# A change to a kernel

A Trainium2 kernel in raw Bass. Each change is traced through the code before it is run; then its result is given, and at the end why.

## The inputs

The reference program's inputs, by name, type and shape:

~~~text
x: float32 [2, 2048, 512]
ctx_2048: float32 [2, 154, 1024]
L0_attn_Wqkv: float32 [512, 1536]
L0_attn_bqkv: float32 [1536]
L0_attn_Wproj: float32 [512, 512]
L0_attn_bproj: float32 [512]
L0_attn_mapping: int32 [2048]
L0_xattn_Wq: float32 [512, 1024]
L0_xattn_Wkv: float32 [1024, 2048]
L0_xattn_null_kv: float32 [2, 64]
L0_xattn_Wout: float32 [1024, 512]
L0_xattn_ln_scale: float32 [512]
L0_xattn_ln_bias: float32 [512]
L0_ffn_Wr: float32 [512, 8]
L0_ffn_br: float32 [8]
L0_ffn_W1: float32 [8, 512, 512]
L0_ffn_b1: float32 [8, 512]
L0_ffn_W2: float32 [8, 512, 512]
L0_ffn_b2: float32 [8, 512]
~~~

## The kernel

This version passes the check below. Parts that the changes do not touch are left out, as marked.

~~~python
import concourse.bass as bass
from concourse import mybir
from concourse.alu_op_type import AluOpType as ALU
from contextlib import ExitStack
F32 = mybir.dt.float32
F32R = mybir.dt.float32r
BF16 = mybir.dt.bfloat16
I32 = mybir.dt.int32
ACT = mybir.ActivationFunctionType
AX = mybir.AxisListType
P = 128
B, M, D = 2, 2048, 512
T = B * M
NT = T // P
G = 4
NG = NT // G
# ... lines 17 to 22 left out
EPS1 = 1e-5
# ... lines 24 to 34 left out
BURSTS = ((0, 3), (3, 6), (6, 8))
NS = len(BURSTS)
# ... lines 37 to 42 left out
def need(eng, sem, value):
    if not isinstance(value, int) or value > 0:
        eng.wait_ge(sem, value)
# ... lines 46 to 56 left out
def decoder_kernel(nc, x, ctx, wqkv, bqkv, wproj, bproj, mapping, wq2, wkv2, null_kv, wout, ln_scale, ln_bias,
# ... lines 58 to 66 left out
    with ExitStack() as keep:
        def sb(name, shape, dt=F32, stack=keep):
            return stack.enter_context(nc.sbuf_tensor(name, shape, dt))
# ... lines 70 to 73 left out
        def retire(pool):
            assert pool is nc.gpsimd
# ... lines 76 to 78 left out
        banks = keep.enter_context(nc.psum_tensor("bank", [P, 8, 512], F32))
        bank = [banks[:, n, :] for n in range(8)]
# ... lines 81 to 112 left out
        with nc.Block() as block:
            stage_a = ExitStack()
            with stage_a:
# ... lines 116 to 128 left out
                with ExitStack() as st:
# ... lines 130 to 135 left out
                    tail = self_attention(nc, block, sem, retire, lambda *a: sb(*a, stack=st), late, banks, x_rows, x_tiles, x1_tiles, ident, head_mask,
# ... lines 137 to 140 left out
            with ExitStack() as st:
                tail = cross_attention(nc, block, sem, retire, lambda *a: sb(*a, stack=st), lay, tail, banks, x1_tiles, out_tiles, slots_dram, slot_tiles,
# ... lines 143 to 147 left out
def setup(nc, block, sem, sb, bank, x_rows, ctx, wqkv, bqkv, wproj, bproj, mapping, wkv2, null_kv, ln_scale, ln_bias, wr, br,
# ... lines 149 to 220 left out
    def _(sp):
# ... lines 222 to 258 left out
        with nc.allow_non_contiguous_dma(reason="32 bytes of a row"):
# ... lines 260 to 317 left out
    def _(act):
# ... lines 319 to 344 left out
        for n in range(NC):
            split(n + 1)
            for c in range(HB if n < KB else 3):
                act.wait_ge(kv_done, m + 1)
                src = bank[2 + m % 3]
                if n < KB:
                    main, rest = (0, P) if c == 0 else (REM + 1, 0)
                    act.activation(k2[:, :, HB * n + c, main:main + P],
                                   src[:, 0:2 * P].rearrange("p (b k) -> p b k", b=B), ACT.Copy, scale=SCALE2)
                    act.activation(k2[:, :, HB * n + c, rest:rest + REM],
                                   src[:, 2 * P:2 * P + 64].rearrange("p (b k) -> p b k", b=B)[:, :, 0:REM],
                                   ACT.Copy, scale=SCALE2).then_inc(kv_evac, 1)
# ... lines 357 to 368 left out
        for c, place in ((0, LC), (1, REM)):
            act.activation(k2[:, :, c::2, place:place + 1],
                           null_k[:, 0:1].rearrange("p (a b c) -> p a b c", a=1, b=1)
                           .to_broadcast([P, B, KI // 2, 1]), ACT.Copy, scale=SCALE2)
# ... lines 373 to 390 left out
    def _(dve):
# ... lines 392 to 417 left out
        def norm(b):
# ... lines 419 to 427 left out
            dve.tensor_scalar(var_eps[:, :], mv[:, :, 1], EPS1, None, ALU.add).then_inc(xk_eps, 1)
# ... lines 429 to 520 left out
    def _(pe):
# ... lines 522 to 563 left out
        for n in range(NC):
            if n > 0:
                pe.wait_ge(raw_low, n + 1)
            for c in range(HB if n < KB else 3):
                evicted(m)
                for k in range(KC):
# ... lines 570 to 580 left out
                    else:
                        for a in (wc_h, wc_l):
                            last = pe.matmul(bank[2 + m % 3][:, 0:CB], ct_h[:, k, 2 * P:3 * P], a[:, n % 2, k, :],
                                             start=k == 0 and a is wc_h, stop=k == KC - 1 and a is wc_l)
# ... lines 585 to 621 left out
def self_attention(nc, block, sem, retire, sb, late, banks, x_rows, x_tiles, x1_tiles, ident, head_mask, minus_half, bproj_b, wq_h, wq_l,
# ... lines 623 to 644 left out
    names = ("stats_done aggr_done eps_done rstd_done normed "
             "x_turned x_high x_low q_done q_evac k_ready v_ready s_done s_top s_shifted s_exp a_done sum_done "
# ... lines 647 to 655 left out
    s_banks, a_banks = banks[:, 0:4, 0:P], banks[:, 0:4, P:2 * P]
    sum_bank, r_bank, o_bank = banks[:, 4, :], banks[:, 4, :], banks[:, 5, :]
    x_bank, q_bank = ([banks[:, 6, :], banks[:, 7, :]] for _ in range(2))
    def there(i):
        return 0 <= i < NG
    def tiled(n):
        return 0 <= n < NT
    SPLIT_AT = (8, 9, 10, 12, 13, 14, 16, 17)
    e_banks = banks[:, 0:2, :]
    v_bank = [banks[:, 5, :], banks[:, 4, :]]
# ... lines 666 to 673 left out
    def _(sp):
# ... lines 675 to 706 left out
        for t in range(G):
            sp.wait_ge(x1_stored[t], 16 * NG)
    @block.gpsimd
    def _(pool):
# ... lines 711 to 736 left out
        def step(i, t, n):
# ... lines 738 to 741 left out
            if t and i < NG:
# ... lines 743 to 769 left out
        for i in range(NG):
# ... lines 771 to 775 left out
    def _(act):
        def expo(n):
            act.wait_ge(s["s_shifted"], n + 1)
            act.activation(prob[:, n % 2, :], prob[:, n % 2, :], ACT.Exp, scale=SCALE1).then_inc(s["s_exp"], 1)
        def q_copy(i, c):
            act.wait_ge(s["q_done"], KD * i + c + 1)
            if i == NG:
# ... lines 783 to 817 left out
        def step(i, t, n):
            if t == 0:
                xt_copy(i + 1, 0)
                xt_copy(i + 1, 1)
                if tiled(n):
                    expo(n)
# ... lines 824 to 826 left out
            elif i + 1 < NG:
# ... lines 828 to 833 left out
            if t == 3:
                q_copy(i + 1, 5 if i + 1 == NG else 3)
            if t in (0, 1, 2) and tiled(n):
                expo(n + 1)
# ... lines 838 to 843 left out
        def late_keys(c):
            act.wait_ge(late["kv_done"], late["made"] + c + 1)
            act.activation(k1[:, c, NSEG:2 * NSEG, :],
                           banks[:, 2 + (late["made"] + c) % 3, :].rearrange("p (s k) -> p s k", s=NSEG), ACT.Identity,
# ... lines 848 to 868 left out
        for i in range(NG):
# ... lines 870 to 873 left out
        q_copy(NG, 6)
        wo_split(1)
        first_expo(1)
        q_copy(NG, 7)
    @block.vector
    def _(dve):
        def row_stats(m):
# ... lines 881 to 889 left out
            dve.tensor_scalar(var_eps[:, k:k + 1], mv[:, k, 1:2], EPS1, None, ALU.add).then_inc(s["eps_done"], 1)
# ... lines 891 to 895 left out
        def shift(n):
            s3 = s_banks.rearrange("p h (j q) -> p h j q", q=BLK)
# ... lines 898 to 1062 left out
        for i in range(NG):
# ... lines 1064 to 1067 left out
        dve.wait_ge(s["q_done"], KD * NG)
# ... lines 1069 to 1077 left out
    def _(pe):
# ... lines 1079 to 1085 left out
        def queries(i, c, begin=0, end=KD):
            if begin == 0:
                pe.wait_ge(s["x_low"], G * (i + 1))
                need(pe, s["q_evac"], KD * i + c - 1)
                if i == NG:
                    pe.wait_ge(s["w_low"], len(SPLIT_AT))
            for k in range(begin, end):
                last = product(pe, q_bank[c % 2][:, :],
                               [a[:, k, c * P:(c + 1) * P] for a in ((big_h, big_l) if i == NG else (wq_h, wq_l))],
# ... lines 1095 to 1097 left out
        def scores(n, mixed_before):
# ... lines 1099 to 1103 left out
            for j in range(2):
                for c in range(KD):
                    for h in range(4):
                        heads, keys = slice(32 * h, 32 * h + 32), slice(32 * c, 32 * c + 32)
                        last = pe.matmul(s_banks[keys, h, BLK * j:BLK * (j + 1)],
# ... lines 1109 to 1112 left out
        def sums(n):
            pe.wait_ge(s["s_exp"], n + 1)
# ... lines 1115 to 1124 left out
        def values(n, shifted_before):
            hold(pe, s["v_ready"], n + 1)
            hold(pe, s["s_exp"], n + 1)
# ... lines 1128 to 1147 left out
        def first_scores(b):
# ... lines 1149 to 1153 left out
            pe.wait_ge(s["q_evac"], KD * NG + end)
# ... lines 1155 to 1191 left out
        def middle(i, t, n):
# ... lines 1193 to 1198 left out
            if i + 1 < NG:
# ... lines 1200 to 1203 left out
        def last(i, n):
            if tiled(n):
                sums(n)
            queries(i + 1, 5 if i + 1 == NG else 3)
# ... lines 1208 to 1213 left out
        def late_keys(c):
            m = late["made"] + c
            pe.wait_ge(late["kv_evac"], m - 2 + late["evicted"] - late["made"] - KD)
            for k in range(KD):
                last = product(pe, banks[:, 2 + m % 3, :], [a[:, k, c * P:(c + 1) * P] for a in late["wkv"][0]],
# ... lines 1219 to 1245 left out
        for i in range(NG):
# ... lines 1247 to 1252 left out
        queries(NG, 6)
        first_scores(1)
        queries(NG, 7)
# ... lines 1256 to 1258 left out
def cross_attention(nc, block, sem, retire, sb, lay, late, banks, x1_tiles, out_tiles, slots_dram, slot_tiles, w1, w2, ident, upper,
# ... lines 1260 to 1274 left out
    rstd = {k: sb(f"b_{k}_rstd", [P, G if k == "y" else 1]) for k in kinds}
    neg_wr = sb("b_neg_wr", [P, E])
    l_sum = sb("b_l_sum", [P, E])
    logit = sb("b_logit", [P, G, E])
    q_e, onehot = sb("b_q_e", [P, G, E]), sb("b_onehot", [P, G, E])
    p_e, r_e = q_e, onehot
    before = sb("b_before", [P, G + 1, E])
    routing = sb("b_routing", [P, 6, G])
    c4 = {k: routing[:, j, :] for j, k in enumerate(("top4", "sum4", "gate4", "rank4", "pos4", "slot4"))}
    counts = sb("b_counts", [P, 2, G, E])
    slot_idx = sb("b_slot_idx", [P, G], I32)
    names = ("padded wr_summed wr_negated wr_padded parted parts_kept x_loaded0 x_loaded1 x_loaded2 x_loaded3 x_normed x_turned "
             "x_high x_low q_done q_evac s_done s_max s_exp s_recip s_scaled pt_turned pt_evac pt_evac_act o_done "
             "ot_high ot_low w_done w_evac w_centred xr_biased x2_made y_turned y_evac l_done l_summed l_evac l_ready "
             "route_step route_exp counted counts_read routed scattered expert_high expert_low first_normed "
             "first_turned first_high first_low numbered placed mine_normed mine_high mine_low").split()
    s = {n: sem("b_" + n) for n in names}
    xr_loaded = [sem(f"b_xr_loaded{k}") for k in range(2 * G)]
    x2_stored = [sem(f"b_x2_stored{k}") for k in range(2 * G)]
    first_rows = [sem(f"b_first_rows{k}") for k in range(G)]
    expert_loaded = [sem("b_expert_loaded0"), sem("b_expert_loaded1")]
    ln = {k: {n: sem(f"b_{k}_{n}") for n in ("stats", "aggr", "eps", "rstd")} for k in kinds}
    s_banks, pt_bank, w_bank, q_bank, xy_bank = banks[:, 0:2, :], *(banks[:, k, :] for k in (2, 3, 4, 5))
    ot_bank = (banks[:, 6, :], banks[:, 7, :])
    NB = NG // B
    HERE = {0: 0, 1: 1, 2: 4, 3: 6}
    BATCHES = [(G * g, G) for g in range(NG - 1)] + [(NT - G, G - 1), (NT - 1, 1)]
    LAST = len(BATCHES) - 1
    STEPS = [21 + c for _, c in BATCHES[:LAST - 1]] + [23, 16]
    BASE = [sum(STEPS[:r]) for r in range(len(BATCHES))]
    TOPS, CHOSEN, READY = 2, 6, 14
    SENT = [16 * sum(c for _, c in BATCHES[:r]) for r in range(len(BATCHES) + 1)]
    new_raw = qt[:, 0, :, :].rearrange("p c t -> p (c t)").rearrange("p (a n) -> p a n", a=2)
    new_h, new_l = (a[:, :, :].rearrange("p k n -> p (k n)").rearrange("p (m n) -> p m n", m=2) for a in (wq_h, wq_l))
    half = 4 * KI * G * P
    mine, numbers = lay("b_mine", [P, D], F32, "wide", half), lay("b_numbers", [P, CAP], F32, "wide", half + 8 * D)
    mine_h, mine_l = lay("b_mine_h", [P, D], F32R, "wide", half + 16 * D), lay("b_mine_l", [P, D], F32R, "wide", half + 20 * D)
    numbers_i = lay("b_numbers_i", [P, CAP], I32, "wide", half + 24 * D)
    picked = lay("b_picked", [P, CAP], F32R, "wide", half + 28 * D)
    def run(step):
        for i in range(NG + 1):
            for t in range(G):
                step(i, t, G * i + t)
    def there(i):
        return 0 <= i < NG
    def tiled(n):
        return 0 <= n < NT
    def quartered(n):
# ... lines 1323 to 1332 stand in the diff
    def row(n):
        return rows[:, n // G % 2, n % G, 0:D]
    @block.sync
    def _(sp):
        def load_rows(i):
            need(sp, s["scattered"], SENT[max(i - 1, 0)])
            for m in range(G * i, G * (i + 1)):
                need(sp, x2_stored[m % (2 * G)], 16 * (m // (2 * G)))
                sp.dma_start(row(m), x1_tiles[:, m, :]).then_inc(xr_loaded[m % (2 * G)], 16)
        def step(i, t, n):
            if n == NT - G - 1:
                need(sp, s["s_done"], NS * n)
                for m, w in enumerate((w1, w2)):
                    sp.dma_start(new_raw[:, m, :].rearrange("p (k n) -> p k n", k=KD),
                                 w[0, :, :].rearrange("(k p) n -> p k n", p=P)).then_inc(expert_loaded[m], 16)
            if tiled(n - 2):
                need(sp, s["x2_made"], n - 1)
                sp.dma_start(out_tiles[:, n - 2, :], row(n - 2)).then_inc(x2_stored[(n - 2) % (2 * G)], 16)
            if t == 0 and there(i + 2):
                for k in range(G):
                    need(sp, s["x_turned"], G * i + k + 1)
                    sp.dma_start(xn[:, k, :], x1_tiles[:, G * (i + 2) + k, :]).then_inc(s[f"x_loaded{k}"], 16)
            if t == 3 and there(i + 1):
                load_rows(i + 1)
        load_rows(0)
        run(step)
        sp.wait_ge(s["scattered"], SENT[LAST])
        for k in range(G):
            sp.wait_ge(x2_stored[k], 16 * NT // (2 * G))
            sp.dma_start(rows[:, 0, k, :], slot_tiles[:, k, :]).then_inc(first_rows[k], 16)
        for k in range(G, 2 * G):
            sp.wait_ge(x2_stored[k], 16 * NT // (2 * G))
    @block.gpsimd
    def _(pool):
        def power(kind, count):
            hold(pool, ln[kind]["eps"], count)
            k = (count - 1) % G if kind == "y" else 0
            pool.tensor_tensor(rstd[kind][:, k:k + 1], var_eps[kind][:, :], minus_half[:, 0:1], ALU.pow)\
                .then_inc(ln[kind]["rstd"], 1)
        def add_bias(n):
            hold(pool, xr_loaded[n % (2 * G)], 16 * (n // (2 * G) + 1))
            pool.tensor_tensor(row(n), row(n), lnb_b[:, :], ALU.add).then_inc(s["xr_biased"], 1)
        def scatter(r, begin=0, end=G):
            first, c = BATCHES[r]
            hold(pool, s["routed"], r + 1)
            for m in range(first + begin, first + min(end, c)):
                pool.indirect_dma_start(out=slots_dram, out_offset=bass.IndirectOffsetOnAxis(
                    ap=slot_idx[:, m % G:m % G + 1], axis=0), in_=rows[:, m // G % 2, m % G, :], in_offset=None)\
                    .then_inc(s["scattered"], 16)
        def step(i, t, n):
            if t == 3 and 0 < i < NG - 1:
# ... lines 1384 to 1386 left out
            if n == NT - 1:
                hold(pool, s["s_done"], NS * (NT - 1))
# ... lines 1389 to 1409 left out
            if not deferred(i, t) and tiled(n - 1):
# ... lines 1411 to 1413 left out
            if deferred(i, t) and tiled(n - 1):
                power("w", n)
        for i in range(NG + 1):
# ... lines 1417 to 1421 left out
    def _(act):
        def expo(n, b):
            need(act, s["s_max"], NS * (n - 1) + b + 1)
            for j in range(*BURSTS[b]):
                for h in range(2):
                    o = (j - BURSTS[b][0]) * L2
                    last = act.activation(prob[:, n % 2, j, h:h + 2 * L2 - 1:2], burst_banks(n, b)[:, h, o:o + L2], ACT.Exp,
                                          bias=neg_top[:, n % 2, h, j:j + 1],
                                          accum_out=total[:, n % 2, h, j:j + 1])
            last.then_inc(s["s_exp"], 1)
# ... lines 1432 to 1451 left out
        def w_copy(n):
            need(act, s["w_done"], n + 1)
            need(act, s["x2_made"], n)
# ... lines 1455 to 1459 left out
        def turned_y(n):
            need(act, s["y_turned"], n + 1)
            act.activation(yt[:, :, :], xy_bank.rearrange("p (c t) -> p c t", c=KD), ACT.Copy)\
                .then_inc(s["y_evac"], 1)
        def keep_parts(n):
            need(act, s["parted"], n)
            act.activation(yt[:, 0, :], xy_bank[:, P:2 * P], ACT.Copy).then_inc(s["parts_kept"], 1)
        def first_norm(k):
            act.wait_ge(first_rows[k], 16)
            act.activation(xn[:, k, :], rows[:, 0, k, 0:D], ACT.Identity, bias=rows[:, 0, k, D + 2:D + 3],
                           scale=rows[:, 0, k, D + 3:D + 4]).then_inc(s["first_normed"], 1)
        def wo_split(u):
            act.wait_ge(late["wo_loaded"][u], 16)
            act.activation(wo_part(wo_h, u), wo_part(late["wo_raw"], u), ACT.Copy).then_inc(late["wo_high"], 1)
        def first_expo():
            act.wait_ge(late["e_max"], NS)
            act.wait_ge(late["e_padded"], 1)
            for j in range(*BURSTS[NS - 1]):
                for h in range(2):
                    o = (j - BURSTS[NS - 1][0]) * L2
                    last = act.activation(prob[:, 0, j, h:h + 2 * L2 - 1:2], s_banks[:, h, o:o + L2], ACT.Exp,
                                          bias=neg_top[:, 0, h, j:j + 1], accum_out=total[:, 0, h, j:j + 1])
            last.then_inc(late["e_exp"], 1)
        def opening():
            xt_copy(1, 0)
            xt_copy(1, 1)
            first_expo()
            xt_copy(1, 2)
            xt_copy(1, 3)
            pt_copy(0, 0)
            wo_split(2)
            act.wait_ge(s["padded"], 1)
            expo(1, 0)
            q_copy(1, 0)
            pt_copy(0, 2)
            pt_copy(0, 3)
            expo(1, 1)
            q_copy(1, 1)
            wo_split(3)
            expo(1, 2)
            ot_copy(0, 0)
            ot_copy(0, 1)
            q_copy(1, 2)
        def expert_split(k):
            m, cols = k // 4, slice(k % 4 * 512, k % 4 * 512 + 512)
            if k % 4 == 0:
                act.wait_ge(expert_loaded[m], 16)
# ... lines 1507 to 1518 stand in the diff
            expert_split(2 * t + 1)
            expo(n + 1, 2)
            ot_copy(n, 0)
            ot_copy(n, 1)
        def step(i, t, n):
            turning, querying = t == 0 and there(i + 1), there(i + 1)
            if n == 0:
                opening()
                return
            if i == NG - 1 and t < 3:
                closing(t, n)
                return
            if n == NT:
                turned_y(n - 2)
                route_exp(LAST - 1)
                w_copy(n - 1)
                turned_y(n - 1)
                route_exp(LAST)
                first_norm(0)
                first_norm(1)
                need(act, s["route_step"], BASE[LAST] + 10)
                spare = rows[:, (NT - 1) // G % 2, (NT - 1) % G, :]
                act.activation(mine[:, :], spare[:, 0:D], ACT.Identity, bias=spare[:, D + 2:D + 3],
                               scale=spare[:, D + 3:D + 4]).then_inc(s["mine_normed"], 1)
                need(act, s["mine_normed"], 1)
                act.activation(mine_h[:, :], mine[:, :], ACT.Copy).then_inc(s["mine_high"], 1)
                first_norm(2)
                first_norm(3)
                for k in range(KD):
                    need(act, s["first_turned"], k + 1)
                    act.activation(xt_h[:, k, :], first_banks[k], ACT.Copy).then_inc(s["first_high"], 1)
            if n >= NT:
                return
            if tiled(n):
                pt_copy(n, 0)
            if n == NT - 1:
                expert_split(6)
            if t == 2 and there(i - 1):
                route_exp(i - 1)
            if turning:
                xt_copy(i + 1, 0)
                xt_copy(i + 1, 1)
            if tiled(n + 1):
                expo(n + 1, 0)
            if tiled(n):
                pt_copy(n, 2)
            if turning:
# ... lines 1566 to 1568 left out
            if turning:
# ... lines 1570 to 1572 left out
            if tiled(n + 1):
                expo(n + 1, 1)
            if t == 1 and querying:
                q_copy(i + 1, 1 if i else 3)
            if not deferred(i, t) and not turning and tiled(n - 1):
# ... lines 1578 to 1580 left out
            if turning and tiled(n - 1):
# ... lines 1582 to 1584 left out
            if n == NT - 1:
                expert_split(7)
# ... lines 1587 to 1590 left out
            if tiled(n + 1):
                expo(n + 1, 2)
            if tiled(n):
                ot_copy(n, 0)
            if deferred(i, t) and tiled(n - 1):
# ... lines 1596 to 1598 left out
            if turning:
# ... lines 1600 to 1604 left out
    def _(dve):
        dve.memset(before[:, :, :], 0.0)
        def norm_stats(kind, count, src, eps):
            dve.bn_stats(stats[kind][:, :], src).then_inc(ln[kind]["stats"], 1)
            hold(dve, ln[kind]["stats"], count)
            both = mean_var(count - 1) if kind == "y" else mv[kind][:, :]
            dve.bn_aggr(both, stats[kind][:, :]).then_inc(ln[kind]["aggr"], 1)
            need(dve, ln[kind]["aggr"], count)
            dve.tensor_scalar(var_eps[kind][:, :], both[:, 1:2], eps, None, ALU.add)\
                .then_inc(ln[kind]["eps"], 1)
        def mean_var(n):
            return rows[:, n // G % 2, n % G, D + 2:D + 4]
        def top(n, b):
            first, end = BURSTS[b]
            need(dve, s["s_done"], NS * (n - 1) + b + 1)
# ... lines 1620 to 1622 left out
        def scale(n, b):
            first, end = BURSTS[b]
            need(dve, s["s_exp"], NS * (n - 1) + b + 1)
            heads = recip[:, n % 2, :, first:end]
            dve.reciprocal(heads, total[:, n % 2, :, first:end]).then_inc(s["s_recip"], 1)
            need(dve, s["s_recip"], NS * (n - 1) + b + 1)
            p = prob[:, n % 2, first:end, 0:2 * L2].rearrange("p j (k h) -> p j k h", h=2)
            dve.tensor_tensor(p, p, heads.rearrange("p h (j k) -> p j k h", k=1)
                              .to_broadcast([P, end - first, L2, 2]), ALU.mult).then_inc(s["s_scaled"], 1)
# ... lines 1632 to 1645 left out
        def w_stats(n):
            need(dve, s["w_evac"], n + 1)
            norm_stats("w", n + 1, ws[:, :], EPS2)
            dve.scalar_tensor_tensor(ws[:, :], ws[:, :], mv["w"][:, 0:1], lns_b[:, :], ALU.subtract, ALU.mult)\
                .then_inc(s["w_centred"], 1)
        def x_stats(i, k):
            need(dve, s[f"x_loaded{k}"], 16 * (i + 1))
            norm_stats("x", G * i + k + 1, xn[:, k, :], EPS1)
# ... lines 1654 to 1657 left out
        def add_residual(n):
            need(dve, s["w_centred"], n + 1)
            need(dve, ln["w"]["rstd"], n + 1)
            need(dve, s["xr_biased"], n + 1)
            dve.scalar_tensor_tensor(row(n), ws[:, :], rstd["w"][:, :], row(n), ALU.mult, ALU.add)\
                .then_inc(s["x2_made"], 1)
# ... lines 1664 to 1688 left out
        def route_tops(r):
            c, k, _, _ = places(r)
            lg, top4, rank4 = logit[:, k, :], c4["top4"][:, k], c4["rank4"][:, k]
            need(dve, s["l_ready"], BATCHES[r][0] + c)
            router(BASE[r], [
                lambda: dve.tensor_reduce(top4, lg, AX.X, ALU.max),
                lambda: dve.tensor_tensor(q_e[:, k, :], lg, by8(top4, c), ALU.subtract),
                lambda: dve.tensor_tensor(r_e[:, k, :], lg, by8(top4, c), ALU.is_ge),
                lambda: dve.tensor_tensor(r_e[:, k, :], r_e[:, k, :], rev_by(c), ALU.mult),
                lambda: dve.tensor_reduce(rank4, r_e[:, k, :], AX.X, ALU.max),
                lambda: dve.tensor_tensor(onehot[:, k, :], rev_by(c), by8(rank4, c), ALU.is_equal),
            ])
        def route_gates(r):
            c, k, m, here = places(r)
            gate, slot, spare = c4["gate4"][:, k], c4["slot4"][:, k], token_f[:, m]
            def put(col):
                return here[:, k, col:col + 1].rearrange("p t a -> p (t a)")
            need(dve, s["route_exp"], r + 1)
            need(dve, ln["y"]["rstd"], BATCHES[r][0] + c)
            router(BASE[r] + CHOSEN, [
                lambda: dve.tensor_reduce(c4["sum4"][:, k], p_e[:, k, :], AX.X, ALU.add),
                lambda: dve.reciprocal(gate, c4["sum4"][:, k]),
                lambda: dve.tensor_tensor(put(D + 3), rstd["y"][:, k], gate, ALU.mult),
                lambda: dve.scalar_tensor_tensor(put(D + 2), put(D + 2), -1.0, put(D + 3), ALU.mult, ALU.mult),
                lambda: dve.tensor_copy(put(D), gate),
                lambda: dve.tensor_scalar(put(D + 1).bitcast(I32), token_int[:, m], 0, None, ALU.add),
                lambda: dve.tensor_scalar(slot, c4["rank4"][:, k], -float(CAP), float(CAP * E - T), ALU.mult,
                                          ALU.add),
                lambda: dve.tensor_tensor(slot, slot, spare, ALU.subtract),
            ])
# ... lines 1719 to 1840 left out
                .then_inc(s["first_low"], 1)
        def first_top():
            first, end = BURSTS[NS - 1]
            dve.wait_ge(late["e_done"], NS)
            dve.tensor_reduce(neg_top[:, 0, :, first:end],
                              s_banks[:, :, 0:(end - first) * L2].rearrange("p h (j k) -> p h j k", k=L2), AX.X,
                              ALU.max, negate=True).then_inc(late["e_max"], 1)
        def first_scale():
            first, end = BURSTS[NS - 1]
            dve.wait_ge(late["e_exp"], NS)
            heads = recip[:, 0, :, first:end]
            dve.reciprocal(heads, total[:, 0, :, first:end]).then_inc(late["e_recip"], 1)
            dve.wait_ge(late["e_recip"], NS)
            p = prob[:, 0, first:end, 0:2 * L2].rearrange("p j (k h) -> p j k h", h=2)
            dve.tensor_tensor(p, p, heads.rearrange("p h (j k) -> p j k h", k=1)
                              .to_broadcast([P, end - first, L2, 2]), ALU.mult).then_inc(late["e_scaled"], 1)
        def wo_split(u):
            dve.wait_ge(late["wo_high"], u + 1)
            dve.tensor_tensor(wo_part(wo_l, u), wo_part(late["wo_raw"], u), wo_part(wo_h, u).bitcast(F32),
                              ALU.subtract).then_inc(late["wo_low"], 1)
        def opening():
            dve.memset(prob[:, 1, :, 2 * L2:PAIR], 0.0).then_inc(s["padded"], 1)
            first_top()
            xt_copy(1, 0)
            xt_copy(1, 1)
            first_scale()
            xt_copy(1, 2)
            xt_copy(1, 3)
            top(1, 0)
            pt_copy(0, 1)
            dve.memset(wr_sb[:, :, E:Q], 0.0).then_inc(s["wr_padded"], 1)
            dve.wait_ge(s["wr_summed"], 1)
            dve.tensor_scalar(neg_wr[:, :], w_bank[:, 0:E], -1.0, None, ALU.mult).then_inc(s["wr_negated"], 1)
            wo_split(2)
            scale(1, 0)
            top(1, 1)
            pt_copy(0, 4)
            scale(1, 1)
            top(1, 2)
            wo_split(3)
            scale(1, 2)
            ot_copy(0, 0)
            ot_copy(0, 1)
        def expert_split(k):
            m, cols = k // 4, slice(k % 4 * 512, k % 4 * 512 + 512)
            need(dve, s["expert_high"], k + 1)
            dve.tensor_tensor(new_l[:, m, cols], new_raw[:, m, cols], new_h[:, m, cols].bitcast(F32),
                              ALU.subtract).then_inc(s["expert_low"], 1)
# ... lines 1889 to 1900 stand in the diff
            pt_copy(n, 4)
            scale(n + 1, 1)
            top(n + 1, 2)
            w_stats(n - 1)
            scale(n + 1, 2)
            ot_copy(n, 0)
            ot_copy(n, 1)
# ... lines 1908 to 1917 stand in the diff
                opening()
                return
            if i == NG - 1 and t < 3:
                closing(t, n)
                return
            if n == NT:
                need(dve, s["x2_made"], n - 1)
                norm_stats("y", n - 1, row(n - 2), EPS1)
                route_apart(LAST - 1)
                w_stats(n - 1)
                expert_split(4)
                expert_split(5)
                add_residual(n - 1)
                need(dve, s["x2_made"], n)
                norm_stats("y", n, row(n - 1), EPS1)
                add_counts(LAST - 1)
                expert_split(6)
                expert_split(7)
                logits(n - 1)
                route_last()
                for k in range(KD):
                    first_rest(k)
            if n >= NT:
                return
            if turning:
                xt_copy(i + 1, 0)
            if tiled(n + 1):
                top(n + 1, 0)
            if tiled(n):
                pt_copy(n, 1)
            if tiled(n + 1):
                top(n + 1, 1)
            if turning:
                xt_copy(i + 1, 1)
            if t == 1 and there(i + 2):
                x_stats(i, 0)
            if t == 2 and there(i - 1):
                route_gates(i - 1)
            if t == 3 and there(i - 1):
                route_slots(i - 1)
            if tiled(n + 1):
# ... lines 1959 to 1965 stand in the diff
            if tiled(n - 2) and not turning:
                need(dve, s["x2_made"], n - 1)
                norm_stats("y", n - 1, row(n - 2), EPS1)
            if t == 1 and there(i + 2):
                x_norm(i, 0)
            if n == 2:
                x_norm(0, 1)
            if turning:
                xt_copy(i + 1, 3)
                need(dve, s["x2_made"], n - 1)
                norm_stats("y", n - 1, row(n - 2), EPS1)
            if n == NT - 1:
                need(dve, s["numbered"], 1)
                dve.tensor_copy(numbers[:, :], numbers_i[:, :]).then_inc(s["numbered"], 1)
            if tiled(n):
                pt_copy(n, 4)
            if n == 1:
                top(2, 2)
                scale(2, 1)
                scale(2, 2)
                ot_copy(1, 0)
# ... lines 1987 to 1993 stand in the diff
            if tiled(n + 1):
                if t == 0:
                    top(n + 1, 2)
                    scale(n + 1, 1)
# ... lines 1998 to 2004 stand in the diff
            if tiled(n + 1):
                scale(n + 1, 2)
            if n == NT - 1:
                add_residual(n - 1)
                logits(n - 2)
                ot_copy(n, 0)
                ot_copy(n, 1)
                return
            if tiled(n):
                ot_copy(n, 0)
            if not deferred(i, t) and tiled(n):
                ot_copy(n, 1)
            if t == 2 and there(i - 1):
# ... lines 2018 to 2027 stand in the diff
    @block.tensor
    def _(pe):
        def turn_p(n, u):
            if u == 0:
                need(pe, s["s_scaled"], NS * n)
            evac, value = ((s["pt_evac"], 2 * n), (s["pt_evac_act"], 3 * n + 1), (s["pt_evac"], 2 * n + 1),
                           (s["pt_evac_act"], 3 * n + 2), (s["pt_evac_act"], 3 * n + 3))[u]
            need(pe, evac, value)
            for k in range(4):
                if u == 0:
                    o = 2 * PAIR * k + 2 * P
                    src = flat[:, n % 2, o:o + P]
                else:
                    o = 2 * PAIR * (u - 1) + (k if k < 2 else PAIR + 2 * (REM + 1) + k - 2)
                    src = flat[:, n % 2, o:o + 2 * P - 1:2]
                last = pe.transpose(pt_bank[:, k * P:(k + 1) * P], src, ident[:, :])
# ... lines 2044 to 2053 stand in the diff
                for h in range(2):
                    rows_h, o = slice(D2 * h, D2 * h + D2), (j - first) * L2
                    last = pe.matmul(burst_banks(n, b)[:, h, o:o + L2],
                                     qt[rows_h, n // G % 2, j, n % G * P:(n % G + 1) * P],
                                     k2[rows_h, n // (G * NB), j, :], start=True, stop=True)
            last.then_inc(s["s_done"], 1)
        def values(n):
# ... lines 2061 to 2068 stand in the diff
                    pe.matmul(ot_bank[half][:, g * P:(g + 1) * P], v2_rest[rows_h, b, g, :], pt[rows_h, g, :],
                              start=g == 0, stop=False, skip_group_check=True)
            need(pe, s["pt_evac_act"], 3 * n + 3)
            need(pe, s["pt_evac"], 2 * n + 2)
            for g in range(4):
                for half in range(2):
                    for h in range(2):
                        head = 4 * g + 2 * half + h
                        last = pe.matmul(ot_bank[half][h * D2:(h + 1) * D2, g * P:(g + 1) * P],
                                         v2_main[:, b, head * D2:(head + 1) * D2], pt[:, 4 + head, :],
                                         start=False, stop=True, skip_group_check=True)
            last.then_inc(s["o_done"], 1)
        def queries(i, c, first=0, end=KD):
            if first == 0:
                need(pe, s["x_low"], G * i)
                need(pe, s["q_evac"], KI * (i - 1) + c)
            for k in range(first, end):
                last = product(pe, q_bank, [a[:, k, c * P:(c + 1) * P] for a in (wq_h, wq_l)],
                               [a[:, k, :] for a in (xt_h, xt_l)], k == 0, k == KD - 1)
            if end == KD:
                last.then_inc(s["q_done"], 1)
        def output(n, first, end):
            need(pe, s["ot_low"], 2 * n + first // 4 + 1)
            if first == 0:
                need(pe, s["w_evac"], n)
                if n == 0:
                    pe.wait_ge(s["wr_negated"], 1)
                    pe.wait_ge(late["wo_low"], 4)
            for c in range(first, end):
                w = 2 * (c % 4) + c // 4
                last = product(pe, w_bank, [a[:, c, :] for a in (ot_h, ot_l)],
                               [a[:, w, :] for a in (wo_h, wo_l)], c == 0, c == KI - 1)
            if end == KI:
                last.then_inc(s["w_done"], 1)
        def turn_x(i, k):
            need(pe, s["x_normed"], G * (i - 2) + k + 1)
            need(pe, s["x_low"], G * (i - 1) + k - 1)
            if k % 2:
                need(pe, s["q_evac"], KI * (i - 1))
            else:
                need(pe, s["l_evac"], G * (i - 1) - 2)
            for c in range(KD):
                last = pe.transpose((q_bank if k % 2 else xy_bank)[:, c * P:(c + 1) * P],
                                    xn[:, k, c * P:(c + 1) * P], ident[:, :])
            last.then_inc(s["x_turned"], 1)
        def turn_y(n):
            need(pe, s["x2_made"], n + 1)
            need(pe, s["l_evac"], n)
            need(pe, s["counts_read"], min((n - 1) // G, LAST - 1))
            need(pe, s["x_low"], min(G * ((n + 2) // G + 1), NT - G))
            for k in range(KD):
                last = pe.transpose(xy_bank[:, k * P:(k + 1) * P], row(n)[:, k * P:(k + 1) * P], ident[:, :])
# ... lines 2121 to 2142 left out
        def warm(count, cols=D):
            need(pe, s["s_exp"], NS * (NT - 1))
            for _ in range(count):
                pe.matmul(s_banks[:, 0, 0:cols], ident[:, :], lns_b[:, 0:cols], start=True, stop=True)
        def first_turns():
            need(pe, s["w_evac"], NT)
            need(pe, s["q_evac"], KI * (NG - 1))
# ... lines 2150 to 2162 left out
                    last.then_inc(s["first_turned"], 1)
        def pick(part, ready):
            need(pe, s["placed"], 1)
            need(pe, ready, 1)
            for c in range(KD):
                pe.matmul(first_banks[c], part[:, c * P:(c + 1) * P], picked[:, :], start=False, stop=False,
                          skip_group_check=True)
        def quarters(n):
            need(pe, s["y_evac"], n + 1)
            pe.wait_ge(s["wr_padded"], 1)
            for k in range(KD):
                last = pe.matmul(xy_bank[k * Q:k * Q + Q, P:2 * P], wr_sb[:, k, :], yt[:, k, :], start=True, stop=True)
            last.then_inc(s["parted"], 1)
        def logits(n):
            if quartered(n):
                need(pe, s["parts_kept"], n)
                pe.transpose(xy_bank[:, 2 * P:3 * P], yt[:, 0, :], ident[:, :]).then_inc(s["l_done"], 1)
                return
            need(pe, s["y_evac"], n + 1)
            for k in range(KD):
                last = pe.matmul(xy_bank[:, 0:E], yt[:, k, :], wr_sb[:, k, 0:E], start=k == 0, stop=k == KD - 1)
            last.then_inc(s["l_done"], 1)
        def step(i, t, n):
            if n == NT:
                turn_y(n - 2)
                output(n - 1, 0, 2)
                logits(n - 2)
                output(n - 1, 2, 4)
                output(n - 1, 4, 5)
                count(LAST - 1)
                output(n - 1, 5, 8)
                warm(7)
                turn_y(n - 1)
                warm(1, 256)
                logits(n - 1)
                warm(2)
                count_last()
                first_turns()
            if n >= NT:
                return
            if n == 0:
                opening()
                return
            if i == NG - 1 and t < 3:
                closing(t, n)
                return
            past, now, ahead, asked = tiled(n - 1), tiled(n), tiled(n + 1), there(i + 1)
# ... lines 2210 to 2219 stand in the diff
            if now:
                turn_p(n, 1)
            if turning:
                turn_x(i + 1, 1)
            if past:
                output(n - 1, 2, 4)
            if now:
                turn_p(n, 2)
            if turning:
                turn_x(i + 1, 2)
            if asked and t == 3:
                queries(i + 1, 6, 0, 2)
            elif past:
                output(n - 1, 4, 6)
            if now:
                turn_p(n, 3)
            if turning:
                turn_x(i + 1, 3)
            if asked and t == 3:
                queries(i + 1, 6, 2, 4)
            if past:
                if asked and t == 3:
                    output(n - 1, 4, 6)
                else:
                    output(n - 1, 6, 8)
            if asked and t == 1:
                queries(i + 1, 1 if i else 3)
            if now:
                turn_p(n, 4)
            if shown:
                turn_y(n - 2)
            if asked and t == 3:
                queries(i + 1, 7)
            if asked and t < 3 and (i or t > 1):
                queries(i + 1, (0, 2, 4)[t], 0, 2 if t == 0 else KD)
            if quartered(n - 2):
                quarters(n - 2)
            if past and asked and t == 3:
                output(n - 1, 6, 7)
            if ahead:
                scores(n + 1, 2)
            if now:
                values(n)
            if t == 2 and there(i - 1):
                count(i - 1)
            if shown:
                logits(n - 2)
            if past and asked and t == 3:
                output(n - 1, 7, 8)
            if turning:
# ... lines 2270 to 2272 left out
        def closing(t, n):
            scores(n + 1, 0)
            turn_p(n, 0)
            output(n - 1, 0, 2)
            turn_p(n, 1)
            output(n - 1, 2, 4)
# ... lines 2279 to 2281 left out
            output(n - 1, 4, 6)
            turn_p(n, 4)
            output(n - 1, 6, 8)
# ... lines 2285 to 2287 left out
            if t == 2:
                count(NG - 2)
            logits(n - 2)
        def first_scores():
            first, end = BURSTS[NS - 1]
            pe.wait_ge(late["e_exp"], NS - 1)
            pe.wait_ge(late["q_evac"], KD * NG + end)
            for j in range(first, end):
                for h in range(2):
                    rows_h, o = slice(D2 * h, D2 * h + D2), (j - first) * L2
                    last = pe.matmul(s_banks[:, h, o:o + L2], qt[rows_h, 0, j, 0:P], k2[rows_h, 0, j, :], start=True,
                                     stop=True)
            last.then_inc(late["e_done"], 1)
        def opening():
# ... lines 2302 to 2311 left out
            pe.wait_ge(late["e_exp"], NS)
            scores(1, 0)
            pe.wait_ge(late["e_scaled"], NS)
# ... lines 2315 to 2328 left out
def experts(nc, block, sem, sb, late, bank, slot_tiles, out_rows, w1, b1, w2, b2, ident, big_h, big_l, y, xt_h,
# ... lines 2330 to 2420 left out
    def _(act):
# ... lines 2422 to 2425 left out
        def first_bias(k):
            act.wait_ge(late["first_rows"][k], 32)
            act.activation(base[:, 0, k, :], b2_b[:, 0, :], ACT.Copy, scale=rows[:, 0, k, D:D + 1])\
                .then_inc(s["scaled"], 1)
        def scale_bias(e, par):
# ... lines 2431 to 2433 left out
            for k in range(G):
                act.activation(base[:, par, k, :], b2_b[:, par, :], ACT.Copy, scale=rows[:, par, k, D:D + 1])\
# ... lines 2436 to 2592 left out
~~~

## The check

Each version is built for the chip and then run in the instruction-level simulator with its race detector on. The run must end, and the outputs must be finite and agree with the reference within bounds. A version can fail by a data race, a semaphore race, a deadlock, NaN or inf, wrong values, a read of memory that it has not written, or a refusal by the build. The simulator fills memory that was never written with NaN and refuses most reads of bytes that still belong to an earlier tile.

## Change 1, to the kernel above

~~~diff
--- before.py
+++ after.py
@@ -1323,10 +1323,10 @@
         return 0 < n < NT - G - 2
     def deferred(i, t):
         return t == 3 and there(i + 1)
-    def apart(n):
-        return 1 < n < NT - G + 1
+    def spread_burst(n):
+        return (0 if n < NT - G + 1 else 1) if 1 < n < NT else None
     def burst_banks(n, b):
-        return banks[:, 6:8, :] if apart(n) and b == 0 else s_banks
+        return banks[:, 6:8, :] if b == spread_burst(n) else s_banks
     first_banks = [banks[:, k, :] for k in (1, 4, 6, 7)]
     def wo_part(a, u):
         return a[:, 2 * u:2 * u + 2, :]
@@ -1507,12 +1507,12 @@
             act.activation(new_h[:, m, cols], new_raw[:, m, cols], ACT.Copy).then_inc(s["expert_high"], 1)
         def closing(t, n):
             pt_copy(n, 0)
+            expo(n + 1, 0)
             if t == 2:
                 route_exp(NG - 2)
-            expo(n + 1, 0)
-            expert_split(2 * t)
             pt_copy(n, 2)
             pt_copy(n, 3)
+            expert_split(2 * t)
             expo(n + 1, 1)
             w_copy(n - 1)
             turned_y(n - 2)
@@ -1889,12 +1889,17 @@
         def closing(t, n):
             top(n + 1, 0)
             pt_copy(n, 1)
+            if t == 0:
+                w_stats(n - 2)
             if t == 2:
-                route_gates(NG - 2)
+                route_tops(NG - 2)
+                expert_split(1)
             add_residual(n - 2)
             need(dve, s["x2_made"], n - 1)
             norm_stats("y", n - 1, row(n - 2), EPS1)
             scale(n + 1, 0)
+            if t == 2:
+                route_gates(NG - 2)
             top(n + 1, 1)
             if t:
                 expert_split(2 * t - 2)
@@ -1908,10 +1913,8 @@
             if t == 2:
                 read_counts(NG - 2)
             logits(n - 2)
-            if t == 1:
-                route_tops(NG - 2)
-            if t:
-                expert_split(2 * t - 1)
+            if t == 2:
+                expert_split(3)
         def step(i, t, n):
             turning = t == 0 and there(i + 1)
             if n == 0:
@@ -1959,7 +1962,7 @@
                 scale(n + 1, 0)
             if turning:
                 xt_copy(i + 1, 2)
-            if (t == 0 or n in (2, NT - 1)) and tiled(n - 2):
+            if (t == 0 or t == 1 and i or n in (2, NT - 1)) and tiled(n - 2):
                 add_residual(n - 2)
             if n == 2:
                 x_stats(0, 1)
@@ -1987,7 +1990,7 @@
                 ot_copy(1, 1)
                 w_stats(0)
                 return
-            if not deferred(i, t) and tiled(n - 1):
+            if not deferred(i, t) and not turning and tiled(n - 1):
                 w_stats(n - 1)
             if t and there(i + 2):
                 x_stats(i, t)
@@ -1998,7 +2001,7 @@
                 else:
                     scale(n + 1, 1)
                     top(n + 1, 2)
-            if not deferred(i, t) and n != NT - 1 and tiled(n - 1):
+            if not deferred(i, t) and not turning and n != NT - 1 and tiled(n - 1):
                 add_residual(n - 1)
             if t and there(i + 2):
                 x_norm(i, t)
@@ -2018,10 +2021,10 @@
                 read_counts(i - 1)
             if tiled(n - 2):
                 logits(n - 2)
-            if deferred(i, t) and tiled(n - 1):
-                w_stats(n - 1)
             if deferred(i, t) and tiled(n):
                 ot_copy(n, 1)
+            if deferred(i, t) and tiled(n - 1) and i < NG - 2 or turning:
+                w_stats(n - 1)
             if t == 1 and there(i - 1):
                 route_tops(i - 1)
         run(step)
@@ -2044,10 +2047,11 @@
             last.then_inc(s["pt_turned"], 1)
         def scores(n, b):
             first, end = BURSTS[b]
-            if apart(n) and b == 0:
+            aside = spread_burst(n)
+            if b == aside:
                 need(pe, s["ot_low"], 2 * (n - 1))
             else:
-                need(pe, s["s_exp"], NS * (n - 1) + (0 if apart(n) and b == 1 else b))
+                need(pe, s["s_exp"], NS * (n - 1) + (b - 1 if b - 1 == aside else b))
             if n % G == 0:
                 need(pe, s["q_evac"], KI * (n // G - 1) + end)
             for j in range(first, end):
@@ -2061,8 +2065,8 @@
             b = n // (G * NB)
             need(pe, s["pt_evac_act"], 3 * n + 1)
             need(pe, s["ot_low"], 2 * n)
-            if apart(n + 1):
-                need(pe, s["s_exp"], NS * n + 1)
+            if spread_burst(n + 1) is not None:
+                need(pe, s["s_exp"], NS * n + spread_burst(n + 1) + 1)
             for g in range(4):
                 for half in range(2):
                     rows_h = slice(64 * half, 64 * half + 64)
@@ -2210,10 +2214,10 @@
             turning, shown = asked and t == 0, tiled(n - 2)
             if now:
                 turn_p(n, 0)
+            if past:
+                output(n - 1, 0, 2)
             if turning:
                 turn_x(i + 1, 0)
-            if past:
-                output(n - 1, 0, 2)
             if ahead:
                 scores(n + 1, 0)
                 scores(n + 1, 1)
~~~

### Trace

1. The diff, in its order.
 - `apart` becomes `spread_burst`, and `burst_banks` follows it. Tiles 2..28 keep burst 0 in banks 6, 7; tiles 29..31 now place burst 1 there.
 - ACT `closing`: `expo(n + 1, 0)` and `expert_split(2 * t)` change places with their neighbours.
 - DVE `closing`: `w_stats(n - 2)` is added at t = 0; `route_tops`, `route_gates`, `expert_split(1)` and `expert_split(3)` move.
 - DVE `step`: `add_residual` and `w_stats` move for turning steps, and the late `w_stats` is skipped at i = NG-2, t = 3.
 - PE: waits change in `scores` and `values`; `output(n - 1, 0, 2)` now precedes `turn_x(i + 1, 0)`.

2. Constants: T = 4096, NT = 32, NG = 8, NB = 4, NS = 3. `1 < n < NT` with NT-G+1 = 29 gives None for n = 0, 1, 32; 0 for 2..28; 1 for 29..31. For n = 1, `b - 1 == aside` compares with None, which is false, so the wait is `b`, as before.

3. Is the s_banks wait right for tiles 29..31?
 - `scores(29, 0)` waits s_exp >= 84, so all bursts of tile 28 have been read.
 - `scores(29, 2)` has b-1 = 1 = aside, so it waits 84 + 1 = 85. That is burst 0 of tile 29, the previous tenant of s_banks.
 - Exp waits s_max, so the maximum has been read too.
 - For tile 2, burst 1 waits 3·1 + 0 = 3 and burst 2 waits 5, as before the change.
 - `scores(30, 0)` waits 87, all three bursts of tile 29. This covers the banks.

4. Are banks 6, 7 free for burst 1 of tile 29? `scores(29, 1)` waits ot_low >= 2·28 = 56: both halves of tiles 0..27. The subtract that raises ot_low is the last reader of tile 27's half. Then `values(28)` overwrites banks 6, 7. It waits `NS * n + spread_burst(n + 1) + 1` = 86, which is exp of burst 1 of tile 29. `values(30)` waits 92, and `values(31)` sees None because no tile 32 exists. `values(27)` waits 82, burst 0 of tile 28. Bursts 0 and 1 are both three wide, so offsets `(j - first) * L2` fit as before. The Trainium skill on PSUM makes collisions a bank-and-quadrant matter; each reader or writer here is ordered by one of these waits.

5. Can the wait in `values(n)` hang? ACT `closing` reaches `expo(n + 1, 1)` after pt_copy 0, `expo(n + 1, 0)`, at t = 2 `route_exp(NG - 2)`, pt_copy 2, 3 and `expert_split(2 * t)`. It needs DVE `top(n + 1, 1)`, which precedes DVE's pt_copy 4. `values(n)` already waits for pt_evac 2n+2, so the new wait adds only the ACT exp. None of those ACT calls needs `values(n)` of the same step. `scores(n + 1, 1)` sits in an unprinted line of `closing`; its place before `values` is not visible, though the order of bursts implies it.

6. Do w_stats and add_residual still alternate?
 - n = 2: add(0), stats(1), add(1).
 - n = 3: stats(2), late.
 - n = 4: add(2), late stats(3).
 - n = 5: `t == 1 and i` gives add(3), then stats(4), add(4).
 - n = 6: stats(5), add(5). n = 7: stats(6).
 - n = 24: add(22), stats(23). n = 25: add(23), stats(24), add(24). n = 26: stats(25), add(25).
 - n = 27: i = 6 is not < 6 and turning is false, so nothing.
 - n = 28, closing t = 0: stats(26), add(26), stats(27).
 - n = 29: add(27), stats(28). n = 30: add(28), stats(29).
 - n = 31: add(29), stats(30), add(30). n = 32: stats(31), add(31).
 Each tile occurs once, in order. `or turning` at n = 0 is unreachable, since `opening()` returns.

7. Does a later add break a waiter of x2_made? ACT `w_copy(4)` needs x2_made 4, which is add(3) in step 5, ahead of norm_stats "y" for row(3), whose own wait is 4. `turn_y(3)` in PE step 5 waits 4. DVE ahead of add(3) needs `top(6, 0)`, `top(6, 1)`, pt_copy 1 and scale 0, all fed by PE work before `turn_y`, and `x_stats(1, 0)`, whose load SP issues in step 4. At n = 28, `w_stats(26)` needs w_evac 27, and `w_copy(26)` needs only w_done 27 and x2_made 26, which is add(25) of step 26. No cycle appears.

8. Does the Pool order still match? The printed line is `if deferred(i, t) and tiled(n - 1): power("w", n)`, with three lines hidden under the non-deferred test. In a turning step w_stats(n-1) now comes after `logits(n - 2)`. If Pool served "w" before "y" there, and logits needed the y rstd, a cycle would follow. On DVE, norm "y" precedes w_stats, while x_stats follows w_stats in non-deferred steps and precedes it in deferred ones. That alone explains the split, with "x" between and "y" earlier. Turning steps have no `x_stats`. The deciding lines are left out; the printed ones show no cycle. At n = 27 Pool holds for eps 27, which `w_stats(26)` gives before add(26) asks for it.

9. Are single buffers ws, mv, var_eps and rstd of "w" reused safely? `w_stats(m+1)` comes after add(m), which waited on rstd m+1, so Pool has read var_eps. `w_copy(m+1)` waits x2_made m+1, so ws is done with. The late placement keeps this.

10. Routing of batch 6: `route_tops(6)` moves from closing t = 1 to t = 2. It needs l_ready 28, and `logits(27)` runs at the end of t = 1 on the same engine. `logits(28)`, which rewrites logit slot 0, is at the end of t = 2, after the tops. `route_gates(6)` waits route_exp 7; ACT issues `route_exp(6)` after `expo(31, 0)`, which needs only `top(31, 0)`, the first DVE call. Gates follow `scale(31, 0)`, so no cycle. Router steps stay in the order tops, gates, then counts.

11. expert_split on DVE: t = 1 gives 0; t = 2 gives 1, 2, 3; step 32 gives 4..7. ACT has raised expert_high to 2 at t = 0, 4 at t = 1, 6 at t = 2 and 8 in step 31, so each wait is met. ACT's split 0 is now later, hence its overwrite of wq_h is no earlier.

12. PE `output(n - 1, 0, 2)` before `turn_x`: at n = 4 it needs ot_low 7 and w_evac 3, both produced in step 3 work (`ot_copy(3, ...)`, `w_copy(2)`). Neither depends on step 4's x transposes, so the swap closes.

13. Weighing: the riskiest new access is burst 1 of tiles 29..31 in banks 6, 7, closed on entry by ot_low 2(n-1) and on exit by `need(pe, s["s_exp"], NS * n + spread_burst(n + 1) + 1)`. The remaining doubt is a deadlock through Pool's or closing's unprinted order. No printed line leads to a failure, so a pass is the forecast.

Verdict before the run: it passes the check (chance of passing: 82 in 100).

### Result

The version failed with a data race.

~~~text
RaceCondition: Single-core race (core 0)
READ(b_y_rstd) without proper synchronization with prior op WRITE(b_y_rstd) which is Pool instruction #397, but this READ is only synchronized with Pool instructions through #396.
Prior Instruction I-10394 :  PL TensorTensor out=[dt.float32@b_y_rstd_set:[[4, 128], [1, 1]]] in=[dt.float32@b_var_set+2:[[3, 128], [1, 1]], dt.float32@minus_half_set:[[4, 128], [1, 1]]] op=AluOpType.pow  update:S[b_y_rstd]++1
Current Instruction I-14071 : DVE TensorTensor wait:S[b_route_step]>=158 out=[dt.float32@rows_set+515:[[4128, 128], [516, 4]]] in=[dt.float32@b_y_rstd_set:[[4, 128], [1, 4]], dt.float32@b_routing_set+8:[[24, 128], [1, 4]]] op=AluOpType.mult  update:S[b_route_step]++1
~~~

## Trying a fix

The read waits `b_route_step` 158. `BASE[6]` is 150 and `CHOSEN` 6, so it is the third operation of `route_gates(6)`, reading all four columns of `rstd["y"]`. The Pool write goes to column 0. `power` uses `(count - 1) % G`, so counts 25 and 29 share that column. The gates wait for 28, which covers tile 24 but not tile 28. In `closing` at n = 30, `norm_stats("y", 29, row(28), EPS1)` lets Pool overwrite column 0. The change moved `route_gates(NG - 2)` from before that call to after `scale(n + 1, 0)`. One repair is to finish the gates' read before eps 29 is raised. Waiting for 29 would order the access but use tile 28's value for tile 24. The printed `step` calls gates before that norm.

~~~diff
--- before.py
+++ after.py
@@ -1896,9 +1896,9 @@
                 expert_split(1)
             add_residual(n - 2)
+            if t == 2:
+                route_gates(NG - 2)
             need(dve, s["x2_made"], n - 1)
             norm_stats("y", n - 1, row(n - 2), EPS1)
             scale(n + 1, 0)
-            if t == 2:
-                route_gates(NG - 2)
             top(n + 1, 1)
             if t:
~~~

The chained router steps now read column 0 before eps 29 lets Pool write it. The new risk is a hang: the gates need `route_exp` 7, which ACT issues after `expo(31, 0)`, fed by `top(31, 0)` at the head of the same DVE step, and `route_tops(6)` also comes earlier. No count changes. What remains is a second fault in the late steps, where several ACT, Pool and PE lines are left out, so a pass is likely but not certain. Chance of passing: 84 in 100.

The patched version passed the check.

The run confirms that the read and Pool's later write are now ordered; the patched version was not run on a chip. The patch cures the fault. It gives up the placing of `route_gates(NG - 2)` after `scale(n + 1, 0)`; `route_tops(NG - 2)` stays at t = 2 and the other moves stay. That the router steps are chained rests on a left-out body.

## Why change 1 failed

A wait for a minimum count holds the reader back; by itself it does not hold back the next writer of the same column. Pool's `hold(pool, ln[kind]["eps"], count)` was the protection: before the change, DVE raised that eps only after the gates' chained reads. The fault is real on a chip: the Trainium skill's architecture page says engines run in parallel and synchronize only through semaphores, so tile 24's `put(D + 3)` could take tile 28's rstd.

The trace in hindsight. Step 10 went wrong. It followed `route_gates(6)` past `scale(31, 0)` and settled that move with "so no cycle", testing the gates only for deadlock; the one reuse it checked was that of the logit slot. It never asked who next writes `rstd["y"][:, k]`, an operand of the gates' third operation. Step 9 examined the reuse of `rstd` only for kind "w", where there is one column.

The printed code sufficed: `[P, G if k == "y" else 1]`, `k = (count - 1) % G if kind == "y" else 0`, and the diff context in which the norm with count n-1 = 29 now precedes the gates. Step 13 therefore named the wrong riskiest access and left deadlock as the remaining doubt. The recount of tiles in step 6 and of waits in steps 3 and 4 holds.

Three smaller statements were false without bearing on the race. Step 1 lists `expert_split(3)` as moved, though it stays after `logits(n - 2)` at t = 2. Step 8 has `x_stats` follow `w_stats` in non-deferred steps, though `x_stats(i, 0)` at t = 1 and `x_stats(0, 1)` at n = 2 precede it. Step 8 also has norm "y" precede `w_stats` on DVE, though at n = 28 the added `w_stats(26)` comes before that step's norm.

To carry over. When a reader of memory that is reused moves later on its queue, check that the next writer of the same bytes still waits for something that shows the read complete.
